# Narrower scatter window, half-group message pipeline and earlier slot refill in the edge loops of a raw two-layer GNN kernel

A Trainium2 kernel in raw Bass, reviewed for correctness before it was run.

## The reference

~~~python
import numpy as np
import jax
import jax.numpy as jnp
def _softmax(x, axis=-1):
    return jax.nn.softmax(x, axis=axis)
def _gelu(x):
    return jax.nn.gelu(x, approximate=True)
def _silu(x):
    return jax.nn.silu(x)
def _sigmoid(x):
    return jax.nn.sigmoid(x)
def _layernorm(x, axis=-1, eps=1e-05):
    m = jnp.mean(x, axis=axis, keepdims=True)
    v = jnp.var(x, axis=axis, keepdims=True)
    return (x - m) / jnp.sqrt(v + eps)
def _scatter_add(tgt, idx, src, axis=0):
    return tgt.at[idx].add(src)
def _segment_sum(src, seg, n):
    return jax.ops.segment_sum(src, seg, n)
kernel_name = 'mk_gnn_preln_d2_gnn_r32_e87aa8'
def setup_inputs(seed: int=0):
    np.random.seed(seed)
    _w = jnp.asarray
    def _rec_inputs():
        import jax
        import jax.numpy as jnp
        _gk = jax.random.key(seed)
        x = -0.0001006 + 1 * jax.random.normal(jax.random.fold_in(_gk, 1), (3125, 96), jnp.float32)
        _s = jax.random.randint(jax.random.fold_in(_gk, 2), (25000,), 0, 3125, jnp.int32)
        _d = jax.random.randint(jax.random.fold_in(_gk, 3), (25000,), 0, 3125, jnp.int32)
        _loop = jnp.arange(3125, dtype=jnp.int32)
        src = jnp.concatenate([_s, _d, _loop])
        dst = jnp.concatenate([_d, _s, _loop])
        _o = jnp.argsort(dst, stable=True)
        src = src[_o]
        dst = dst[_o]
        edge_attr_32 = 0.000196303 + 1.00016 * jax.random.normal(jax.random.fold_in(_gk, 11), (53125, 32), jnp.float32)
        return (x, src, dst, edge_attr_32)
    x, src, dst, edge_attr_32 = _rec_inputs()
    def _L0_gnn_setup():
        import jax, jax.numpy as jnp
        import numpy as np
        N_NODES = 50000
        DEGREE = 16
        N_EDGES = N_NODES * DEGREE
        D_FEAT = 96
        def _make_edge_index():
            dst = jnp.repeat(jnp.arange(N_NODES, dtype=jnp.int64), DEGREE)
            off = jnp.tile(jnp.arange(1, DEGREE + 1, dtype=jnp.int64), N_NODES)
            src = (dst + off) % N_NODES
            return jnp.stack([src, dst], axis=0)
        key = jax.random.key(seed)
        kx, kw, kb = jax.random.split(key, 3)
        x = jax.random.normal(kx, (N_NODES, D_FEAT), dtype=jnp.float32)
        W = jax.random.normal(kw, (D_FEAT, D_FEAT), dtype=jnp.float32) * (1.0 / np.sqrt(D_FEAT))
        B = jax.random.normal(kb, (D_FEAT, D_FEAT), dtype=jnp.float32) * (1.0 / np.sqrt(D_FEAT))
        edge_index = _make_edge_index()
        return {'x': x, 'edge_index': edge_index, 'W': W, 'B': B}
    _L0_gnn_all = _L0_gnn_setup()
    _L0_gnn_in = {k: v for k, v in _L0_gnn_all.items() if k in ('W', 'B')}
    del _L0_gnn_all
    def _L1_gnn_setup():
        import jax, jax.numpy as jnp
        import numpy as np
        N_NODES = 50000
        N_EDGES = 25000
        IN_DIM = 96
        OUT_DIM = 96
        EDGE_DIM = 32
        BN_EPS = 1e-05
        key = jax.random.key(seed)
        ks = jax.random.split(key, 12)
        x = jax.random.normal(ks[0], (N_NODES, IN_DIM), dtype=jnp.float32)
        edge_index = jax.random.randint(ks[1], (2, N_EDGES), 0, N_NODES, dtype=jnp.int64)
        edge_attr = jax.random.normal(ks[2], (N_EDGES, EDGE_DIM), dtype=jnp.float32)
        We = jax.random.normal(ks[3], (EDGE_DIM, IN_DIM), dtype=jnp.float32) / np.sqrt(EDGE_DIM)
        be = jnp.zeros((IN_DIM,), dtype=jnp.float32)
        W1 = jax.random.normal(ks[4], (IN_DIM, OUT_DIM), dtype=jnp.float32) / np.sqrt(IN_DIM)
        b1 = jnp.zeros((OUT_DIM,), dtype=jnp.float32)
        W2 = jax.random.normal(ks[5], (OUT_DIM, OUT_DIM), dtype=jnp.float32) / np.sqrt(OUT_DIM)
        b2 = jnp.zeros((OUT_DIM,), dtype=jnp.float32)
        gamma = jnp.ones((OUT_DIM,), dtype=jnp.float32)
        beta = jnp.zeros((OUT_DIM,), dtype=jnp.float32)
        return {'x': x, 'edge_index': edge_index, 'edge_attr': edge_attr, 'We': We, 'be': be, 'W1': W1, 'b1': b1, 'W2': W2, 'b2': b2, 'gamma': gamma, 'beta': beta}
    _L1_gnn_all = _L1_gnn_setup()
    _L1_gnn_in = {k: v for k, v in _L1_gnn_all.items() if k in ('We', 'be', 'W1', 'b1', 'W2', 'b2', 'gamma', 'beta')}
    del _L1_gnn_all
    return {'x': x, 'src': src, 'dst': dst, 'edge_attr_32': edge_attr_32, 'L0_gnn_W': _L0_gnn_in['W'], 'L0_gnn_B': _L0_gnn_in['B'], 'L1_gnn_We': _L1_gnn_in['We'], 'L1_gnn_be': _L1_gnn_in['be'], 'L1_gnn_W1': _L1_gnn_in['W1'], 'L1_gnn_b1': _L1_gnn_in['b1'], 'L1_gnn_W2': _L1_gnn_in['W2'], 'L1_gnn_b2': _L1_gnn_in['b2'], 'L1_gnn_gamma': _L1_gnn_in['gamma'], 'L1_gnn_beta': _L1_gnn_in['beta']}
def reference(x, src, dst, edge_attr_32, L0_gnn_W, L0_gnn_B, L1_gnn_We, L1_gnn_be, L1_gnn_W1, L1_gnn_b1, L1_gnn_W2, L1_gnn_b2, L1_gnn_gamma, L1_gnn_beta):
    import jax
    import jax.numpy as jnp
    def _L0_gnn_ref(x, edge_index, W, B):
        import jax, jax.numpy as jnp
        import numpy as np
        N_NODES = 50000
        DEGREE = 16
        N_EDGES = N_NODES * DEGREE
        D_FEAT = 96
        def _make_edge_index():
            dst = jnp.repeat(jnp.arange(N_NODES, dtype=jnp.int64), DEGREE)
            off = jnp.tile(jnp.arange(1, DEGREE + 1, dtype=jnp.int64), N_NODES)
            src = (dst + off) % N_NODES
            return jnp.stack([src, dst], axis=0)
        num_nodes = x.shape[0]
        src, dst = (edge_index[0], edge_index[1])
        msg = x[src]
        agg = jax.ops.segment_sum(msg, dst, num_segments=num_nodes)
        deg = jax.ops.segment_sum(jnp.ones(src.shape[0], dtype=x.dtype), dst, num_segments=num_nodes)
        deg = jnp.where(deg == 0, jnp.ones_like(deg), deg)
        neighbor_term = agg / deg[:, None] @ W.T
        self_term = x @ B.T
        return neighbor_term + self_term
    def _L1_gnn_ref(x, edge_index, edge_attr, We, be, W1, b1, W2, b2, gamma, beta):
        import jax, jax.numpy as jnp
        import numpy as np
        N_NODES = 50000
        N_EDGES = 25000
        IN_DIM = 96
        OUT_DIM = 96
        EDGE_DIM = 32
        BN_EPS = 1e-05
        src = edge_index[0]
        dst = edge_index[1]
        msg = jax.nn.relu(x[src] + edge_attr @ We + be)
        aggr = jax.ops.segment_sum(msg, dst, num_segments=x.shape[0])
        h = x + aggr
        h = jax.nn.relu(h @ W1 + b1) @ W2 + b2
        mean = jnp.mean(h, axis=0)
        var = jnp.mean(jnp.square(h - mean), axis=0)
        h = (h - mean) * jax.lax.rsqrt(var + BN_EPS) * gamma + beta
        return jax.nn.relu(h)
    edge_index = jnp.stack([src, dst])
    h = jnp.maximum(_layernorm(x, axis=-1), 0.0)
    x = x + _L0_gnn_ref(h, edge_index, L0_gnn_W, L0_gnn_B)
    h = jnp.maximum(_layernorm(x, axis=-1), 0.0)
    x = x + _L1_gnn_ref(h, edge_index, edge_attr_32, L1_gnn_We, L1_gnn_be, L1_gnn_W1, L1_gnn_b1, L1_gnn_W2, L1_gnn_b2, L1_gnn_gamma, L1_gnn_beta)
    return x
_drawn_inputs = setup_inputs
def setup_inputs(seed=0):
    import zlib
    import numpy as np
    out = dict(_drawn_inputs(seed))
    spreads = {'L1_gnn_be': (0.0, 0.1),
     'L1_gnn_b1': (0.0, 2.0),
     'L1_gnn_b2': (0.0, 2.0),
     'L1_gnn_gamma': (1.0, 0.2),
     'L1_gnn_beta': (0.0, 0.1)}
    factors = {}
    for name, (base, spread) in spreads.items():
        noise = np.random.default_rng([zlib.crc32(name.encode()), seed]).standard_normal(out[name].shape)
        drawn = base * np.exp(spread * noise) if base else spread * noise
        out[name] = jnp.asarray(drawn.astype(out[name].dtype))
    for name, factor in factors.items():
        out[name] = (out[name] * factor).astype(out[name].dtype)
    return out
~~~

## The kernel before

This version passed the check below.

~~~python
import concourse.bass as bass
from concourse import mybir
from contextlib import ExitStack
N_NODES = 3125
FEAT = 96
EDGE_FEAT = 32
N_EDGES = 53125
TILE = 128
TILES_PER_GROUP = 8
GROUP = TILE * TILES_PER_GROUP
N_GROUPS = -(-N_EDGES // GROUP)
N_TILES = N_GROUPS * TILES_PER_GROUP
PADDED_EDGES = N_TILES * TILE
LAST_TILE = (N_EDGES - 1) // TILE
LAST_ROWS = N_EDGES - LAST_TILE * TILE
SLOTS = 4
ROUNDS = N_GROUPS // SLOTS
WINDOW = 128
N_WINDOWS = -(-N_NODES // WINDOW)
PARTS = 125
PART_SPANS = ((0, 112), (112, PARTS))
BLOCKS = N_NODES // PARTS
ROW = FEAT + 1
BANK = 512
CHUNK_BLOCKS = BANK // ROW
N_CHUNKS = BLOCKS // CHUNK_BLOCKS
CHUNK_NODES = CHUNK_BLOCKS * PARTS
ROUNDS_PER_CHUNK = 3
CHUNK_ROUNDS = [(c * ROUNDS_PER_CHUNK, min((c + 1) * ROUNDS_PER_CHUNK, ROUNDS)) for c in range(N_CHUNKS)]
HALVES = [(0, (CHUNK_BLOCKS + 1) // 2), ((CHUNK_BLOCKS + 1) // 2, CHUNK_BLOCKS)]
EPS = 1e-5
assert N_GROUPS == SLOTS * ROUNDS and BLOCKS * PARTS == N_NODES and LAST_TILE == N_TILES - 1
assert N_CHUNKS * CHUNK_BLOCKS == BLOCKS and CHUNK_ROUNDS[-1][1] == ROUNDS
def chunk_blocks(c):
    return slice(c * CHUNK_BLOCKS, (c + 1) * CHUNK_BLOCKS)
def gnn_two_layers(nc, x, src, dst, dst_grouped, edge_attr, w_neigh, w_self, w_edge, b_edge,
                   w1, b1, w2, b2, gamma, beta, out):
    fp32 = mybir.dt.float32
    i32 = mybir.dt.int32
    ALU = mybir.AluOpType
    ACT = mybir.ActivationFunctionType
    AX = mybir.AxisListType.X
    tables = [nc.dram_tensor(f"feature_table{layer}", (N_NODES, FEAT), fp32, kind="Internal").ap()
              for layer in range(2)]
    def node_major(array):
        return array.rearrange("(b p) f -> p b f", p=PARTS)
    with ExitStack() as ctx:
        def sb(name, shape, dt=fp32):
            return ctx.enter_context(nc.sbuf_tensor(name, shape, dt))
        def sem(name):
            return ctx.enter_context(nc.semaphore(name))
        x_sb = sb("x_sb", [PARTS, BLOCKS, FEAT])
        x_mid = sb("x_mid", [PARTS, BLOCKS, FEAT])
        h = sb("h", [PARTS, BLOCKS, FEAT])
        block_stats = sb("block_stats", [PARTS, BLOCKS, 6])
        mean_var = sb("mean_var", [PARTS, BLOCKS, 2])
        rstd = sb("rstd", [PARTS, BLOCKS])
        degree = sb("degree", [PARTS, BLOCKS])
        hT = sb("hT", [FEAT, N_NODES])
        r1T = sb("r1T", [FEAT, N_NODES])
        h2T = sb("h2T", [FEAT, N_NODES])
        sums = [sb(f"sums{layer}", [ROW, N_NODES + WINDOW]) for layer in range(2)]
        src_idx = sb("src_idx", [TILE, N_TILES + SLOTS * TILES_PER_GROUP], i32)
        slot_idx = sb("slot_idx", [TILE, SLOTS, TILES_PER_GROUP], i32)
        dst_i = sb("dst_i", [TILE, N_TILES], i32)
        dst_f = sb("dst_f", [TILE, N_TILES])
        dst_rel = sb("dst_rel", [TILE, N_TILES])
        dst_pass = sb("dst_pass", [TILE, TILES_PER_GROUP])
        grp_i = sb("grp_i", [N_GROUPS, GROUP], i32)
        grp_min = sb("grp_min", [N_GROUPS, 1])
        grp_max = sb("grp_max", [N_GROUPS, 1])
        grp_odd = sb("grp_odd", [N_GROUPS, 4])
        grp_diag = sb("grp_diag", [N_GROUPS, N_GROUPS])
        starts_i = sb("starts_i", [1, N_GROUPS], i32)
        odd_i = sb("odd_i", [1, 1], i32)
        columns_i = sb("columns_i", [TILE, TILE], i32)
        columns_f = sb("columns_f", [TILE, TILE])
        windows_i = sb("windows_i", [TILE, N_WINDOWS], i32)
        windows_f = sb("windows_f", [TILE, N_WINDOWS])
        part_i = sb("part_i", [TILE, 1], i32)
        part_f = sb("part_f", [TILE, 1])
        identity = sb("identity", [TILE, TILE])
        ones = sb("ones", [N_GROUPS, TILE])
        rows = sb("rows", [TILE, SLOTS, TILES_PER_GROUP, ROW])
        onehot = sb("onehot", [TILE, TILES_PER_GROUP, WINDOW])
        message = sb("message", [TILE, TILES_PER_GROUP, FEAT])
        edges = sb("edges", [EDGE_FEAT + 1, SLOTS, GROUP])
        gate_in = sb("gate_in", [1, 1], i32)
        gate_out = sb("gate_out", [1, 1], i32)
        w_neigh_sb = sb("w_neigh_sb", [ROW, ROW])
        w_self_sb = sb("w_self_sb", [FEAT, FEAT])
        w_edge_sb = sb("w_edge_sb", [EDGE_FEAT + 1, FEAT])
        w1_sb = sb("w1_sb", [FEAT, FEAT])
        w2_sb = sb("w2_sb", [FEAT, FEAT])
        vectors = sb("vectors", [FEAT, 4])
        bn_parts = sb("bn_parts", [FEAT, 2 * N_CHUNKS, 6])
        bn = sb("bn", [FEAT, 2])
        bn_scale = sb("bn_scale", [FEAT, 1])
        bn_shift = sb("bn_shift", [FEAT, 1])
        eps_col = sb("eps_col", [TILE, 1])
        psum = ctx.enter_context(nc.psum_tensor("psum", [TILE, 8, BANK], fp32))
        columns_ps = psum[:, 0, 2 * WINDOW:3 * WINDOW]
        starts_ps = psum[:, 0, WINDOW:WINDOW + N_GROUPS]
        odd_ps = psum[:, 0, WINDOW + N_GROUPS:WINDOW + N_GROUPS + 1]
        half_tiles = TILES_PER_GROUP // 2
        edge_ps = [psum[:, 1 + half, 0:half_tiles * FEAT] for half in range(2)]
        def node_ps(c, width):
            return psum[0:PARTS, 3 + c, 0:CHUNK_BLOCKS * width].rearrange("p (b f) -> p b f", f=width)
        def half_columns(c, half):
            b0, b1_ = HALVES[half]
            return slice(c * CHUNK_NODES + b0 * PARTS, c * CHUNK_NODES + b1_ * PARTS)
        def half_ps(bank, half):
            b0, b1_ = HALVES[half]
            return psum[0:FEAT, bank, 0:(b1_ - b0) * PARTS]
        T_BANKS = (3, 4, 5, 6)
        x_loaded = [sem(f"x_loaded{c}") for c in range(N_CHUNKS)]
        src_loaded = sem("src_loaded")
        dst_loaded = sem("dst_loaded")
        grp_loaded = sem("grp_loaded")
        weights_loaded = sem("weights_loaded")
        edges_loaded = [sem(f"edges_loaded{k}") for k in range(SLOTS)]
        gathered = [sem(f"gathered{k}") for k in range(SLOTS)]
        numbers_made = sem("numbers_made")
        borders_made = sem("borders_made")
        consts_made = sem("consts_made")
        dve_step = sem("dve_step")
        gate_passed = sem("gate_passed")
        slot_ready = sem("slot_ready")
        var_ready = sem("var_ready")
        std_ready = sem("std_ready")
        h_ready = sem("h_ready")
        table_written = [sem(f"table_written{layer}") for layer in range(2)]
        transposed = sem("transposed")
        hT_copied = sem("hT_copied")
        self_done = sem("self_done")
        self_added = sem("self_added")
        diag_ready = sem("diag_ready")
        starts_done = sem("starts_done")
        routing_ready = sem("routing_ready")
        onehot_ready = sem("onehot_ready")
        scattered = sem("scattered")
        pass_shifted = sem("pass_shifted")
        pass_onehot = sem("pass_onehot")
        pass_scattered = sem("pass_scattered")
        sums_done = sem("sums_done")
        neigh_done = sem("neigh_done")
        edge_terms = sem("edge_terms")
        summed = sem("summed")
        message_ready = sem("message_ready")
        hT_summed = sem("hT_summed")
        mm1_done = sem("mm1_done")
        r1_ready = sem("r1_ready")
        mm2_done = sem("mm2_done")
        h2_ready = sem("h2_ready")
        bn_var = sem("bn_var")
        bn_std = sem("bn_std")
        bn_ready = sem("bn_ready")
        resultT_ready = sem("resultT_ready")
        result_done = sem("result_done")
        out_ready = sem("out_ready")
        out_written = sem("out_written")
        b1_col, b2_col, gamma_col, beta_col = (vectors[:, i:i + 1] for i in range(4))
        N_WEIGHTS = 10
        block = ctx.enter_context(nc.Block())
        @block.sync
        def _(sp):
            for c in range(N_CHUNKS):
                for p0, p1 in PART_SPANS:
                    sp.dma_start(x_sb[p0:p1, chunk_blocks(c)],
                                 node_major(x)[p0:p1, chunk_blocks(c)]).then_inc(x_loaded[c], 16)
            for layer in range(2):
                for c in range(N_CHUNKS):
                    sp.wait_ge(h_ready, layer * N_CHUNKS + c + 1)
                    for p0, p1 in PART_SPANS:
                        sp.dma_start(node_major(tables[layer])[p0:p1, chunk_blocks(c)],
                                     h[p0:p1, chunk_blocks(c)]).then_inc(table_written[layer], 16)
                if layer == 0:
                    sp.wait_ge(consts_made, 1)
                    for k in range(SLOTS):
                        sp.dma_start(edges[0:EDGE_FEAT, k, :], edge_attr[k]).then_inc(edges_loaded[k], 16)
            with sp.Fori(1, ROUNDS) as r:
                for k in range(SLOTS):
                    sp.wait_ge(edge_terms, (r - 1) * SLOTS + k + 1)
                    sp.dma_start(edges[0:EDGE_FEAT, k, :],
                                 edge_attr[bass.ds(r * SLOTS + k, 1)].rearrange("g f e -> (g f) e")
                                 ).then_inc(edges_loaded[k], 16)
            for c in range(N_CHUNKS):
                sp.wait_ge(out_ready, c + 1)
                for p0, p1 in PART_SPANS:
                    sp.dma_start(node_major(out)[p0:p1, chunk_blocks(c)],
                                 x_mid[p0:p1, chunk_blocks(c)]).then_inc(out_written, 16)
            for written in (*table_written, out_written):
                sp.wait_ge(written, 32 * N_CHUNKS)
        @block.gpsimd
        def _(pool):
            nc.gpsimd.iota(columns_i[:], pattern=[[1, TILE]], base=0, channel_multiplier=0)
            nc.gpsimd.iota(windows_i[:], pattern=[[WINDOW, N_WINDOWS]], base=0, channel_multiplier=0)
            nc.gpsimd.iota(part_i[:], pattern=[[0, 1]], base=0, channel_multiplier=1)
            nc.gpsimd.drain().then_inc(numbers_made, 1)
            nc.gpsimd.memset(gate_in[:], 0).then_inc(gate_passed, 1)
            for layer in range(2):
                pool.wait_ge(table_written[layer], 32 * N_CHUNKS)
                with pool.Fori(0, ROUNDS) as r:
                    for k in range(SLOTS):
                        if k % 2 == 0:
                            pool.wait_ge(gate_passed, (layer * N_GROUPS + r * SLOTS + k) // 2 + 1)
                            pool.wait_ge(slot_ready, layer * N_GROUPS + r * SLOTS + k + 2)
                            nc.gpsimd.tensor_tensor(gate_out[:], gate_in[:], gate_in[:],
                                                    ALU.add).then_inc(gate_passed, 1)
                        for j in range(TILES_PER_GROUP):
                            nc.gpsimd.indirect_dma_start(
                                out=rows[:, k, j, 0:FEAT], out_offset=None, in_=tables[layer],
                                in_offset=bass.IndirectOffsetOnAxis(ap=slot_idx[:, k, j:j + 1], axis=0),
                            ).then_inc(gathered[k], 16)
        @block.vector
        def _(dve):
            steps = [0]
            def chained(instruction):
                steps[0] += 1
                instruction.then_inc(dve_step, 1)
                dve.wait_ge(dve_step, steps[0])
            def statistics(features, c):
                blocks = range(c * CHUNK_BLOCKS, (c + 1) * CHUNK_BLOCKS)
                for b in blocks:
                    last = nc.vector.bn_stats(block_stats[:, b], features[:, b])
                chained(last)
                for b in blocks:
                    last = nc.vector.bn_aggr(mean_var[:, b], block_stats[:, b])
                last.then_inc(var_ready, 1)
            def normalise(features, c, layer):
                here = chunk_blocks(c)
                dve.wait_ge(std_ready, layer * N_CHUNKS + c + 1)
                nc.vector.reciprocal(rstd[:, here], rstd[:, here])
                for b in range(c * CHUNK_BLOCKS, (c + 1) * CHUNK_BLOCKS):
                    last = nc.vector.tensor_scalar(h[:, b], features[:, b], mean_var[:, b, 0:1], 0.0,
                                                   ALU.subtract, ALU.max)
                chained(last)
                for b in range(c * CHUNK_BLOCKS, (c + 1) * CHUNK_BLOCKS):
                    last = nc.vector.tensor_scalar(h[:, b], h[:, b], rstd[:, b:b + 1], None, ALU.mult)
                last.then_inc(h_ready, 1)
            nc.vector.memset(eps_col[:], EPS).then_inc(consts_made, 1)
            for c in range(N_CHUNKS):
                dve.wait_ge(x_loaded[c], 32)
                statistics(x_sb, c)
                if c > 0:
                    normalise(x_sb, c - 1, 0)
            normalise(x_sb, N_CHUNKS - 1, 0)
            dve.wait_ge(src_loaded, 32)
            nc.vector.tensor_copy(slot_idx[:].rearrange("p s t -> p (s t)"),
                                  src_idx[:, 0:SLOTS * TILES_PER_GROUP]).then_inc(slot_ready, SLOTS)
            chained(nc.vector.memset(w_neigh_sb[:], 0.0))
            nc.vector.memset(w_neigh_sb[FEAT:ROW, FEAT:ROW], 1.0).then_inc(borders_made, 1)
            nc.vector.memset(ones[:], 1.0)
            nc.vector.memset(rows[:, :, :, FEAT:ROW], 1.0)
            nc.vector.memset(sums[0][:], 0.0)
            nc.vector.memset(sums[1][:], 0.0)
            dve.wait_ge(numbers_made, 1)
            nc.vector.tensor_copy(windows_f[:], windows_i[:])
            nc.vector.tensor_copy(columns_ps, columns_i[:])
            nc.vector.tensor_copy(columns_f[:], columns_i[:])
            chained(nc.vector.tensor_copy(part_f[:], part_i[:]))
            nc.vector.tensor_scalar(identity[:], columns_f[:], part_f[:], None, ALU.is_equal)
            chained(nc.vector.memset(edges[EDGE_FEAT:, :, :], 1.0))
            nc.vector.drain().then_inc(consts_made, 1)
            dve.wait_ge(grp_loaded, 16)
            nc.vector.tensor_reduce(grp_min[:], grp_i[:], AX, ALU.min)
            nc.vector.tensor_reduce(grp_max[:], grp_i[:], AX, ALU.max)
            chained(nc.vector.memset(grp_odd[:], 0.0))
            for c in range(N_CHUNKS - 1):
                nc.vector.tensor_scalar(grp_odd[:, 1:2], part_f[0:N_GROUPS], float(CHUNK_ROUNDS[c][1] * SLOTS),
                                        float(CHUNK_NODES), ALU.is_ge, ALU.mult)
                chained(nc.vector.drain())
                chained(nc.vector.tensor_tensor(grp_odd[:, 0:1], grp_odd[:, 0:1], grp_odd[:, 1:2], ALU.add))
            chained(nc.vector.tensor_tensor(grp_odd[:, 2:3], grp_min[:], grp_odd[:, 0:1], ALU.is_lt))
            chained(nc.vector.tensor_tensor(grp_odd[:, 3:4], grp_max[:], grp_min[:], ALU.subtract))
            chained(nc.vector.tensor_scalar(grp_odd[:, 3:4], grp_odd[:, 3:4], float(WINDOW), None, ALU.is_ge))
            chained(nc.vector.tensor_tensor(grp_odd[:, 3:4], grp_odd[:, 3:4], grp_odd[:, 2:3], ALU.add))
            nc.vector.tensor_scalar(grp_diag[:], identity[0:N_GROUPS, 0:N_GROUPS], grp_min[:], None,
                                    ALU.mult).then_inc(diag_ready, 1)
            dve.wait_ge(dst_loaded, 16)
            chained(nc.vector.tensor_copy(dst_f[:], dst_i[:]))
            chained(nc.vector.memset(dst_f[:, LAST_TILE:], -1e6))
            chained(nc.vector.tensor_copy(dst_f[0:LAST_ROWS, LAST_TILE:], dst_i[0:LAST_ROWS, LAST_TILE:]))
            dve.wait_ge(starts_done, 1)
            nc.vector.tensor_tensor(
                dst_rel[:].rearrange("p (g t) -> p g t", t=TILES_PER_GROUP),
                dst_f[:].rearrange("p (g t) -> p g t", t=TILES_PER_GROUP),
                starts_ps.rearrange("p (g o) -> p g o", o=1).to_broadcast(
                    [TILE, N_GROUPS, TILES_PER_GROUP]), ALU.subtract)
            nc.vector.tensor_copy(starts_i[:], starts_ps[0:1])
            chained(nc.vector.tensor_copy(odd_i[:], odd_ps[0:1]))
            nc.vector.drain().then_inc(routing_ready, 1)
            for c in range(N_CHUNKS):
                dve.wait_ge(self_done, c + 1)
                nc.vector.tensor_tensor(x_mid[:, chunk_blocks(c)], x_sb[:, chunk_blocks(c)], node_ps(c, FEAT),
                                        ALU.add).then_inc(self_added, 1)
            def make_onehot(dst_of_edge):
                shape = [TILE, TILES_PER_GROUP, WINDOW]
                return nc.vector.tensor_tensor(
                    onehot[:], columns_ps.rearrange("p (o n) -> p o n", o=1).to_broadcast(shape),
                    dst_of_edge.rearrange("p (t o) -> p t o", o=1).to_broadcast(shape), ALU.is_equal)
            def add_edge_terms(group, k, r):
                dve.wait_ge(gathered[k], (ROUNDS + r + 1) * 16 * TILES_PER_GROUP)
                dve.wait_ge(edge_terms, group + 1)
                for half in range(2):
                    tiles = slice(half * half_tiles, (half + 1) * half_tiles)
                    last = nc.vector.tensor_tensor(
                        message[:, tiles], rows[:, k, tiles, 0:FEAT],
                        edge_ps[half].rearrange("p (t f) -> p t f", f=FEAT), ALU.add)
                last.then_inc(summed, 1)
            def add_window(layer, start):
                window = sums[layer][:, bass.ds(start, WINDOW)]
                nc.vector.tensor_tensor(window, window, psum[0:ROW, 0, 0:WINDOW], ALU.add)
            def scatter_group(layer, r, k, general):
                group = r * SLOTS + k
                group_tiles = bass.ds(group * TILES_PER_GROUP, TILES_PER_GROUP)
                if not general:
                    start = dve.value_load(starts_i[0:1, bass.ds(group, 1)], min_val=0, max_val=N_NODES - 1)
                    make_onehot(dst_rel[:, group_tiles]).then_inc(onehot_ready, 1)
                if layer == 1:
                    add_edge_terms(group, k, r)
                if not general:
                    dve.wait_ge(scattered, layer * N_GROUPS + group + 1)
                    add_window(layer, start)
                else:
                    with dve.Fori(0, N_WINDOWS) as w:
                        passes = (layer * N_GROUPS + group) * N_WINDOWS + w
                        nc.vector.tensor_tensor(
                            dst_pass[:], dst_f[:, group_tiles],
                            windows_f[:, bass.ds(w, 1)].to_broadcast([TILE, TILES_PER_GROUP]),
                            ALU.subtract).then_inc(pass_shifted, 1)
                        dve.wait_ge(pass_shifted, passes + 1)
                        make_onehot(dst_pass[:]).then_inc(pass_onehot, 1)
                        dve.wait_ge(pass_scattered, passes + 1)
                        add_window(layer, w * WINDOW)
                nc.vector.tensor_copy(
                    slot_idx[:, k, :],
                    src_idx[:, bass.ds((group + SLOTS) * TILES_PER_GROUP, TILES_PER_GROUP)]
                ).then_inc(slot_ready, 1)
            def finish_chunk(layer, c):
                chained(nc.vector.drain())
                if layer == 0:
                    sums_ready_c = nc.vector.drain()
                    sums_ready_c.then_inc(sums_done, 1)
                    here = chunk_blocks(c)
                    dve.wait_ge(neigh_done, c + 1)
                    chained(nc.vector.tensor_scalar(degree[:, here], node_ps(c, ROW)[:, :, FEAT], 1.0, None, ALU.max))
                    chained(nc.vector.reciprocal(degree[:, here], degree[:, here]))
                    for b in range(CHUNK_BLOCKS):
                        node_b = c * CHUNK_BLOCKS + b
                        last = nc.vector.scalar_tensor_tensor(
                            x_mid[:, node_b], node_ps(c, ROW)[:, b, 0:FEAT], degree[:, node_b:node_b + 1],
                            x_mid[:, node_b], ALU.mult, ALU.add)
                    chained(last)
                    statistics(x_mid, c)
                    if c == 0:
                        dve.wait_ge(table_written[0], 32 * N_CHUNKS)
                        dve.wait_ge(transposed, 2 * N_CHUNKS)
                    normalise(x_mid, c, 1)
                else:
                    dve.wait_ge(hT_copied, 4 * N_CHUNKS)
                    here = slice(c * CHUNK_NODES, (c + 1) * CHUNK_NODES)
                    nc.vector.tensor_tensor(hT[:, here], hT[:, here], sums[1][0:FEAT, here],
                                            ALU.add).then_inc(hT_summed, 1)
                    for half in range(2):
                        dve.wait_ge(mm2_done, 2 * c + half + 1)
                        cols = h2T[:, half_columns(c, half)]
                        chained(nc.vector.tensor_scalar(cols, half_ps(5 + half, half), b2_col, None, ALU.add))
                        nc.vector.bn_stats(bn_parts[:, 2 * c + half, :], cols).then_inc(h2_ready, 1)
            odd = dve.value_load(odd_i[0:1, 0:1], min_val=0, max_val=2 * N_GROUPS)
            dve.wait_ge(weights_loaded, 16 * N_WEIGHTS)
            def run_layer(layer, general):
                if general:
                    with dve.Fori(0, ROUNDS) as r:
                        for k in range(SLOTS):
                            scatter_group(layer, r, k, general=True)
                    for c in range(N_CHUNKS):
                        finish_chunk(layer, c)
                else:
                    for c, (r0, r1) in enumerate(CHUNK_ROUNDS):
                        with dve.Fori(r0, r1) as r:
                            for k in range(SLOTS):
                                scatter_group(layer, r, k, general=False)
                        finish_chunk(layer, c)
            for layer in range(2):
                before = steps[0]
                with dve.If(odd):
                    run_layer(layer, general=True)
                after = steps[0]
                steps[0] = before
                with dve.Else():
                    run_layer(layer, general=False)
                assert steps[0] == after
            dve.wait_ge(h2_ready, 2 * N_CHUNKS)
            nc.vector.bn_aggr(bn[:], bn_parts[:].rearrange("f c s -> f (c s)")).then_inc(bn_var, 1)
            dve.wait_ge(bn_std, 1)
            chained(nc.vector.reciprocal(bn_scale[:], bn_scale[:]))
            chained(nc.vector.tensor_tensor(bn_scale[:], bn_scale[:], gamma_col, ALU.mult))
            chained(nc.vector.tensor_tensor(bn_shift[:], bn[:, 0:1], bn_scale[:], ALU.mult))
            nc.vector.tensor_tensor(bn_shift[:], beta_col, bn_shift[:], ALU.subtract).then_inc(bn_ready, 1)
            for c in range(N_CHUNKS):
                dve.wait_ge(result_done, c + 1)
                nc.vector.tensor_tensor(x_mid[:, chunk_blocks(c)], x_mid[:, chunk_blocks(c)],
                                        node_ps(c, FEAT), ALU.add).then_inc(out_ready, 1)
        @block.scalar
        def _(act):
            act.dma_start(src_idx[:, 0:N_TILES], src).then_inc(src_loaded, 16)
            act.dma_start(src_idx[:, N_TILES:], src[:, 0:SLOTS * TILES_PER_GROUP]).then_inc(src_loaded, 16)
            act.dma_start(grp_i[:], dst_grouped).then_inc(grp_loaded, 16)
            act.dma_start(dst_i[:], dst).then_inc(dst_loaded, 16)
            def deviations(layer, c):
                act.wait_ge(var_ready, layer * N_CHUNKS + c + 1)
                nc.scalar.activation(rstd[:, chunk_blocks(c)], mean_var[:, chunk_blocks(c), 1], ACT.Sqrt,
                                     bias=eps_col[0:PARTS]).then_inc(std_ready, 1)
            def copy_transposed(layer):
                for n in range(2 * N_CHUNKS):
                    c, half = divmod(n, 2)
                    act.wait_ge(transposed, layer * 2 * N_CHUNKS + n + 1)
                    nc.scalar.copy(hT[:, half_columns(c, half)],
                                   half_ps(T_BANKS[n % 4], half)).then_inc(hT_copied, 1)
            act.wait_ge(consts_made, 1)
            for c in range(N_CHUNKS):
                deviations(0, c)
            for dst_ap, src_ap in ((w_self_sb[:], w_self), (w_edge_sb[0:EDGE_FEAT], w_edge),
                                   (w_edge_sb[EDGE_FEAT:], b_edge), (w1_sb[:], w1), (w2_sb[:], w2),
                                   (b1_col, b1), (b2_col, b2), (gamma_col, gamma), (beta_col, beta)):
                act.dma_start(dst_ap, src_ap).then_inc(weights_loaded, 16)
            act.wait_ge(borders_made, 1)
            act.dma_start(w_neigh_sb[0:FEAT, 0:FEAT], w_neigh).then_inc(weights_loaded, 16)
            copy_transposed(0)
            for c in range(N_CHUNKS):
                deviations(1, c)
            act.wait_ge(self_done, N_CHUNKS)
            copy_transposed(1)
            def relu_messages(group):
                act.wait_ge(summed, group + 1)
                nc.scalar.activation(message[:], message[:], ACT.Relu).then_inc(message_ready, 1)
            def hidden_layer(c):
                for half in range(2):
                    act.wait_ge(mm1_done, 2 * c + half + 1)
                    nc.scalar.activation(r1T[:, half_columns(c, half)], half_ps(3 + half, half), ACT.Relu,
                                         bias=b1_col).then_inc(r1_ready, 1)
            act.wait_ge(routing_ready, 1)
            odd = act.value_load(odd_i[0:1, 0:1], min_val=0, max_val=2 * N_GROUPS)
            act.wait_ge(weights_loaded, 16 * N_WEIGHTS)
            with act.If(odd):
                with act.Fori(0, N_GROUPS) as group:
                    relu_messages(group)
                for c in range(N_CHUNKS):
                    hidden_layer(c)
            with act.Else():
                for c, (r0, r1) in enumerate(CHUNK_ROUNDS):
                    with act.Fori(r0 * SLOTS, r1 * SLOTS) as group:
                        relu_messages(group)
                    hidden_layer(c)
            act.wait_ge(bn_var, 1)
            nc.scalar.activation(bn_scale[:], bn[:, 1:2], ACT.Sqrt, bias=eps_col[0:FEAT]).then_inc(bn_std, 1)
            act.wait_ge(bn_ready, 1)
            act.wait_ge(mm2_done, 2 * N_CHUNKS)
            for c in range(N_CHUNKS):
                here = slice(c * CHUNK_NODES, (c + 1) * CHUNK_NODES)
                nc.scalar.activation(r1T[:, here], h2T[:, here], ACT.Relu, bias=bn_shift[:],
                                     scale=bn_scale[:]).then_inc(resultT_ready, 1)
        @block.tensor
        def _(pe):
            def transpose_h(layer):
                for n in range(2 * N_CHUNKS):
                    c, half = divmod(n, 2)
                    b0, b1_ = HALVES[half]
                    pe.wait_ge(h_ready, layer * N_CHUNKS + c + 1)
                    if n >= 4:
                        pe.wait_ge(hT_copied, layer * 2 * N_CHUNKS + n - 3)
                    for b in range(b0, b1_):
                        last = nc.tensor.transpose(
                            half_ps(T_BANKS[n % 4], half)[:, (b - b0) * PARTS:(b - b0 + 1) * PARTS],
                            h[:, c * CHUNK_BLOCKS + b, :], identity[0:PARTS, 0:PARTS])
                    last.then_inc(transposed, 1)
            pe.wait_ge(consts_made, 2)
            transpose_h(0)
            pe.wait_ge(diag_ready, 1)
            nc.tensor.matmul(starts_ps, ones[:], grp_diag[:], start=True, stop=True)
            nc.tensor.matmul(odd_ps, ones[:], grp_odd[:, 3:4], start=True, stop=True).then_inc(starts_done, 1)
            pe.wait_ge(weights_loaded, 16 * N_WEIGHTS)
            pe.wait_ge(hT_copied, 2 * N_CHUNKS)
            for c in range(N_CHUNKS):
                for b in range(CHUNK_BLOCKS):
                    first = (c * CHUNK_BLOCKS + b) * PARTS
                    last = nc.tensor.matmul(node_ps(c, FEAT)[:, b, :], hT[:, first:first + PARTS], w_self_sb[:],
                                            start=True, stop=True)
                last.then_inc(self_done, 1)
            def scatter(width, lhs, counter):
                for j in range(TILES_PER_GROUP):
                    last = nc.tensor.matmul(psum[0:width, 0, 0:WINDOW], lhs(j), onehot[:, j, :],
                                            start=(j == 0), stop=(j == TILES_PER_GROUP - 1))
                last.then_inc(counter, 1)
            def scatter_group(layer, r, k, general):
                group = r * SLOTS + k
                if layer == 0:
                    lhs, lhs_there = (lambda j: rows[:, k, j, :]), (gathered[k], (r + 1) * 16 * TILES_PER_GROUP)
                else:
                    pe.wait_ge(edges_loaded[k], (r + 1) * 16)
                    for j in range(TILES_PER_GROUP):
                        half, place = divmod(j, half_tiles)
                        last = nc.tensor.matmul(edge_ps[half][:, place * FEAT:(place + 1) * FEAT],
                                                edges[:, k, j * TILE:(j + 1) * TILE], w_edge_sb[:],
                                                start=True, stop=True)
                    last.then_inc(edge_terms, 1)
                    lhs, lhs_there = (lambda j: message[:, j, :]), (message_ready, group + 1)
                width = ROW if layer == 0 else FEAT
                if not general:
                    pe.wait_ge(*lhs_there)
                    pe.wait_ge(onehot_ready, layer * N_GROUPS + group + 1)
                    scatter(width, lhs, scattered)
                else:
                    with pe.Fori(0, N_WINDOWS) as w:
                        pe.wait_ge(*lhs_there)
                        pe.wait_ge(pass_onehot, (layer * N_GROUPS + group) * N_WINDOWS + w + 1)
                        scatter(width, lhs, pass_scattered)
            def finish_chunk(layer, c):
                if layer == 0:
                    pe.wait_ge(sums_done, c + 1)
                    for b in range(CHUNK_BLOCKS):
                        first = (c * CHUNK_BLOCKS + b) * PARTS
                        last = nc.tensor.matmul(node_ps(c, ROW)[:, b, :], sums[0][:, first:first + PARTS],
                                                w_neigh_sb[:], start=True, stop=True)
                    last.then_inc(neigh_done, 1)
                else:
                    pe.wait_ge(hT_summed, c + 1)
                    for half in range(2):
                        nc.tensor.matmul(half_ps(3 + half, half), w1_sb[:], hT[:, half_columns(c, half)],
                                         start=True, stop=True).then_inc(mm1_done, 1)
                    for half in range(2):
                        pe.wait_ge(r1_ready, 2 * c + half + 1)
                        if c > 0:
                            pe.wait_ge(h2_ready, 2 * c)
                        nc.tensor.matmul(half_ps(5 + half, half), w2_sb[:], r1T[:, half_columns(c, half)],
                                         start=True, stop=True).then_inc(mm2_done, 1)
            pe.wait_ge(routing_ready, 1)
            odd = pe.value_load(odd_i[0:1, 0:1], min_val=0, max_val=2 * N_GROUPS)
            pe.wait_ge(self_added, N_CHUNKS)
            for layer in range(2):
                if layer == 1:
                    transpose_h(1)
                    pe.wait_ge(hT_copied, 4 * N_CHUNKS)
                with pe.If(odd):
                    with pe.Fori(0, ROUNDS) as r:
                        for k in range(SLOTS):
                            scatter_group(layer, r, k, general=True)
                    for c in range(N_CHUNKS):
                        finish_chunk(layer, c)
                with pe.Else():
                    for c, (r0, r1) in enumerate(CHUNK_ROUNDS):
                        with pe.Fori(r0, r1) as r:
                            for k in range(SLOTS):
                                scatter_group(layer, r, k, general=False)
                        finish_chunk(layer, c)
            for c in range(N_CHUNKS):
                pe.wait_ge(resultT_ready, c + 1)
                for b in range(CHUNK_BLOCKS):
                    first = (c * CHUNK_BLOCKS + b) * PARTS
                    last = nc.tensor.transpose(node_ps(c, FEAT)[:, b, :], r1T[:, first:first + PARTS],
                                               identity[0:FEAT, 0:FEAT])
                last.then_inc(result_done, 1)
def kernel(x, src, dst, edge_attr_32, L0_gnn_W, L0_gnn_B, L1_gnn_We, L1_gnn_be, L1_gnn_W1, L1_gnn_b1,
           L1_gnn_W2, L1_gnn_b2, L1_gnn_gamma, L1_gnn_beta):
    import numpy as np
    import concourse.bacc as bacc
    from concourse.bass_utils import run_bass_kernel_spmd
    pad = PADDED_EDGES - N_EDGES
    src_p = np.pad(np.asarray(src), (0, pad))
    dst_p = np.pad(np.asarray(dst), (0, pad), mode="edge")
    edge_p = np.pad(np.asarray(edge_attr_32), ((0, pad), (0, 0)))
    arrays = {
        "x": np.asarray(x),
        "src": src_p.reshape(N_TILES, TILE).T,
        "dst": dst_p.reshape(N_TILES, TILE).T,
        "dst_grouped": dst_p.reshape(N_GROUPS, GROUP),
        "edge_attr": edge_p.reshape(N_GROUPS, GROUP, EDGE_FEAT).transpose(0, 2, 1),
        "w_neigh": np.asarray(L0_gnn_W).T,
        "w_self": np.asarray(L0_gnn_B).T,
        "w_edge": np.asarray(L1_gnn_We),
        "b_edge": np.asarray(L1_gnn_be).reshape(1, FEAT),
        "w1": np.asarray(L1_gnn_W1),
        "b1": np.asarray(L1_gnn_b1).reshape(FEAT, 1),
        "w2": np.asarray(L1_gnn_W2),
        "b2": np.asarray(L1_gnn_b2).reshape(FEAT, 1),
        "gamma": np.asarray(L1_gnn_gamma).reshape(FEAT, 1),
        "beta": np.asarray(L1_gnn_beta).reshape(FEAT, 1),
    }
    arrays = {name: np.ascontiguousarray(a) for name, a in arrays.items()}
    nc = bacc.Bacc("TRN2", target_bir_lowering=False, num_devices=1)
    args = [nc.dram_tensor(name, a.shape, mybir.dt.from_np(a.dtype), kind="ExternalInput").ap()
            for name, a in arrays.items()]
    out = nc.dram_tensor("out", (N_NODES, FEAT), mybir.dt.float32, kind="ExternalOutput").ap()
    gnn_two_layers(nc, *args, out)
    result = run_bass_kernel_spmd(nc, [arrays], core_ids=[0])
    return result.results[0]["out"]
~~~

## The change

The scatter window drops from 128 to 80 node columns, since a group of 1024 sorted edges touches only about 60 nodes, so the one-hot build, the scatter matmuls and the window add all shrink. The PSUM constants in bank 0 are pinned to offsets based on `TILE`, so they no longer move with the window. In layer 1 the message is produced, passed through Relu and consumed in two halves, so VectorE, ScalarE and TensorE overlap within a group. The gather slot is also released in layer 1 as soon as the edge sums have read it, instead of after the scatter.

~~~diff
--- before.py
+++ after.py
@@ -14,9 +14,9 @@
 LAST_TILE = (N_EDGES - 1) // TILE
 LAST_ROWS = N_EDGES - LAST_TILE * TILE
 SLOTS = 4
 ROUNDS = N_GROUPS // SLOTS
-WINDOW = 128
+WINDOW = 80
 N_WINDOWS = -(-N_NODES // WINDOW)
 PARTS = 125
 PART_SPANS = ((0, 112), (112, PARTS))
 BLOCKS = N_NODES // PARTS
@@ -98,11 +98,11 @@
         bn_scale = sb("bn_scale", [FEAT, 1])
         bn_shift = sb("bn_shift", [FEAT, 1])
         eps_col = sb("eps_col", [TILE, 1])
         psum = ctx.enter_context(nc.psum_tensor("psum", [TILE, 8, BANK], fp32))
-        columns_ps = psum[:, 0, 2 * WINDOW:3 * WINDOW]
-        starts_ps = psum[:, 0, WINDOW:WINDOW + N_GROUPS]
-        odd_ps = psum[:, 0, WINDOW + N_GROUPS:WINDOW + N_GROUPS + 1]
+        columns_ps = psum[:, 0, 2 * TILE:2 * TILE + WINDOW]
+        starts_ps = psum[:, 0, TILE:TILE + N_GROUPS]
+        odd_ps = psum[:, 0, TILE + N_GROUPS:TILE + N_GROUPS + 1]
         half_tiles = TILES_PER_GROUP // 2
         edge_ps = [psum[:, 1 + half, 0:half_tiles * FEAT] for half in range(2)]
         def node_ps(c, width):
             return psum[0:PARTS, 3 + c, 0:CHUNK_BLOCKS * width].rearrange("p (b f) -> p b f", f=width)
@@ -255,9 +255,9 @@
             nc.vector.memset(sums[0][:], 0.0)
             nc.vector.memset(sums[1][:], 0.0)
             dve.wait_ge(numbers_made, 1)
             nc.vector.tensor_copy(windows_f[:], windows_i[:])
-            nc.vector.tensor_copy(columns_ps, columns_i[:])
+            nc.vector.tensor_copy(columns_ps, columns_i[:, 0:WINDOW])
             nc.vector.tensor_copy(columns_f[:], columns_i[:])
             chained(nc.vector.tensor_copy(part_f[:], part_i[:]))
             nc.vector.tensor_scalar(identity[:], columns_f[:], part_f[:], None, ALU.is_equal)
             chained(nc.vector.memset(edges[EDGE_FEAT:, :, :], 1.0))
@@ -303,23 +303,29 @@
                 dve.wait_ge(gathered[k], (ROUNDS + r + 1) * 16 * TILES_PER_GROUP)
                 dve.wait_ge(edge_terms, group + 1)
                 for half in range(2):
                     tiles = slice(half * half_tiles, (half + 1) * half_tiles)
-                    last = nc.vector.tensor_tensor(
+                    nc.vector.tensor_tensor(
                         message[:, tiles], rows[:, k, tiles, 0:FEAT],
-                        edge_ps[half].rearrange("p (t f) -> p t f", f=FEAT), ALU.add)
-                last.then_inc(summed, 1)
+                        edge_ps[half].rearrange("p (t f) -> p t f", f=FEAT), ALU.add).then_inc(summed, 1)
             def add_window(layer, start):
                 window = sums[layer][:, bass.ds(start, WINDOW)]
                 nc.vector.tensor_tensor(window, window, psum[0:ROW, 0, 0:WINDOW], ALU.add)
+            def refill_slot(group, k):
+                nc.vector.tensor_copy(
+                    slot_idx[:, k, :],
+                    src_idx[:, bass.ds((group + SLOTS) * TILES_PER_GROUP, TILES_PER_GROUP)]
+                ).then_inc(slot_ready, 1)
             def scatter_group(layer, r, k, general):
                 group = r * SLOTS + k
                 group_tiles = bass.ds(group * TILES_PER_GROUP, TILES_PER_GROUP)
                 if not general:
                     start = dve.value_load(starts_i[0:1, bass.ds(group, 1)], min_val=0, max_val=N_NODES - 1)
                     make_onehot(dst_rel[:, group_tiles]).then_inc(onehot_ready, 1)
                 if layer == 1:
                     add_edge_terms(group, k, r)
+                    if not general:
+                        refill_slot(group, k)
                 if not general:
                     dve.wait_ge(scattered, layer * N_GROUPS + group + 1)
                     add_window(layer, start)
                 else:
@@ -332,12 +338,10 @@
                         dve.wait_ge(pass_shifted, passes + 1)
                         make_onehot(dst_pass[:]).then_inc(pass_onehot, 1)
                         dve.wait_ge(pass_scattered, passes + 1)
                         add_window(layer, w * WINDOW)
-                nc.vector.tensor_copy(
-                    slot_idx[:, k, :],
-                    src_idx[:, bass.ds((group + SLOTS) * TILES_PER_GROUP, TILES_PER_GROUP)]
-                ).then_inc(slot_ready, 1)
+                if layer == 0 or general:
+                    refill_slot(group, k)
             def finish_chunk(layer, c):
                 chained(nc.vector.drain())
                 if layer == 0:
                     sums_ready_c = nc.vector.drain()
@@ -432,10 +436,12 @@
                 deviations(1, c)
             act.wait_ge(self_done, N_CHUNKS)
             copy_transposed(1)
             def relu_messages(group):
-                act.wait_ge(summed, group + 1)
-                nc.scalar.activation(message[:], message[:], ACT.Relu).then_inc(message_ready, 1)
+                for half in range(2):
+                    tiles = slice(half * half_tiles, (half + 1) * half_tiles)
+                    act.wait_ge(summed, 2 * group + half + 1)
+                    nc.scalar.activation(message[:, tiles], message[:, tiles], ACT.Relu).then_inc(message_ready, 1)
             def hidden_layer(c):
                 for half in range(2):
                     act.wait_ge(mm1_done, 2 * c + half + 1)
                     nc.scalar.activation(r1T[:, half_columns(c, half)], half_ps(3 + half, half), ACT.Relu,
@@ -487,36 +493,40 @@
                     first = (c * CHUNK_BLOCKS + b) * PARTS
                     last = nc.tensor.matmul(node_ps(c, FEAT)[:, b, :], hT[:, first:first + PARTS], w_self_sb[:],
                                             start=True, stop=True)
                 last.then_inc(self_done, 1)
-            def scatter(width, lhs, counter):
+            def scatter(width, lhs, counter, halfway=None):
                 for j in range(TILES_PER_GROUP):
+                    if halfway and j == half_tiles:
+                        pe.wait_ge(*halfway)
                     last = nc.tensor.matmul(psum[0:width, 0, 0:WINDOW], lhs(j), onehot[:, j, :],
                                             start=(j == 0), stop=(j == TILES_PER_GROUP - 1))
                 last.then_inc(counter, 1)
             def scatter_group(layer, r, k, general):
                 group = r * SLOTS + k
                 if layer == 0:
                     lhs, lhs_there = (lambda j: rows[:, k, j, :]), (gathered[k], (r + 1) * 16 * TILES_PER_GROUP)
+                    halfway = None
                 else:
                     pe.wait_ge(edges_loaded[k], (r + 1) * 16)
                     for j in range(TILES_PER_GROUP):
                         half, place = divmod(j, half_tiles)
                         last = nc.tensor.matmul(edge_ps[half][:, place * FEAT:(place + 1) * FEAT],
                                                 edges[:, k, j * TILE:(j + 1) * TILE], w_edge_sb[:],
                                                 start=True, stop=True)
                     last.then_inc(edge_terms, 1)
-                    lhs, lhs_there = (lambda j: message[:, j, :]), (message_ready, group + 1)
+                    lhs, lhs_there = (lambda j: message[:, j, :]), (message_ready, 2 * group + 1)
+                    halfway = (message_ready, 2 * group + 2)
                 width = ROW if layer == 0 else FEAT
                 if not general:
                     pe.wait_ge(*lhs_there)
                     pe.wait_ge(onehot_ready, layer * N_GROUPS + group + 1)
-                    scatter(width, lhs, scattered)
+                    scatter(width, lhs, scattered, halfway)
                 else:
                     with pe.Fori(0, N_WINDOWS) as w:
                         pe.wait_ge(*lhs_there)
                         pe.wait_ge(pass_onehot, (layer * N_GROUPS + group) * N_WINDOWS + w + 1)
-                        scatter(width, lhs, pass_scattered)
+                        scatter(width, lhs, pass_scattered, halfway)
             def finish_chunk(layer, c):
                 if layer == 0:
                     pe.wait_ge(sums_done, c + 1)
                     for b in range(CHUNK_BLOCKS):
~~~

## The check

The check is the build for the chip, then a run in the instruction-level simulator with its race detector on. The run must end, and the outputs must be finite and agree with the reference within bounds. The ways it can end:

A. it passes
B. a data race: two accesses to the same memory (SBUF, PSUM or DRAM) that nothing orders, a PSUM bank conflict among them
C. a semaphore race: a wait that different increments can meet, or an increment or clear that is not ordered with a wait and can change what the wait sees
D. deadlock or hang: instructions wait on each other for ever, whether the build finds the cycle, the simulator stops, or the run times out
E. NaN or inf turns up in an output or on the way
F. wrong values: finite, but they differ from the reference by more than the check allows
G. a read of memory that was never written or still holds another tile's data, or an access out of bounds
H. the build refuses the kernel: no space, an operand or instruction that the hardware rules do not allow, or a check of the builder such as low-precision accumulation
I. the chip stops the program with an error

## The review, before the run

**Early slot release (least trusted).** In layer 1 on the fast path, `refill_slot` now runs before `dve.wait_ge(scattered, ...)`. Its `slot_ready` increment lets Pool gather into `rows[:, k]` again.
- The only layer 1 readers of `rows` are the two `tensor_tensor` adds just before it on the same engine. TensorE reads `message` there, not `rows`.
- A later VectorE instruction's increment covers earlier reads elsewhere in the passing code. `add_window` reads bank 0 with no increment, and the following `make_onehot(...).then_inc(onehot_ready, 1)` releases TensorE to overwrite it.
- `slot_idx[:, k, :]` is rewritten after `dve.wait_ge(gathered[k], (ROUNDS + r + 1) * 16 * TILES_PER_GROUP)`, so the gathers that read it have landed.
- The next gathers on `gathered[k]` cannot start before that wait has passed, so increments of two rounds do not mix.
- There is one refill per group on every path: early for layer 1 fast, and `if layer == 0 or general` for the rest. Pool's `group + 2` test still means slots k and k+1 are free.
- The last refill reads columns 440 to 447 of 448.

**Half-group counts.** `summed` rises by 2 per group. ScalarE waits for `2 * group + half + 1`, which is 2g+1 and then 2g+2. `message_ready` rises by 2, and TensorE waits for 2g+1 before j=0 and 2g+2 before j=4. Both reach 104 after 52 groups. Each semaphore has one incrementing engine. The general path repeats monotone waits, which is harmless.

**`message`.** The halves are disjoint byte ranges per partition. The next group's VectorE write follows `wait_ge(scattered, ...)`. TensorE reaches that increment only after 2g+2, so both Relu writes and all eight matmul reads are ordered before it.

**`edge_ps` (banks 1 and 2).** TensorE rewrites them for g+1 only after scatter g. That followed both Relus, hence both VectorE reads. The first four scatter matmuls can overlap VectorE's read of bank 2, but they write bank 0.

**Bank 0.** Scatter uses columns 0–79, starts 128–179, odd 180 and columns 256–335, with no overlap. `make_onehot` finishes before scatter through `onehot_ready`, and `add_window` runs after `scattered`. The moved refill touches SBUF only. A semaphore wait inside the accumulation group leaves its start flag alone. Layer 1 still reads row 96 of columns 0–79, which layer 0 wrote with width 97.

**`sums` read after write.** Consecutive windows overlap. The chain `add_window(g)`, then `onehot_ready(g+1)`, then `scattered(g+1)`, then `add_window(g+1)` still orders them. `finish_chunk` opens with a chained drain, which covers the last window.

**Window size.** Mean degree is 17, so 1024 edges span about 60 nodes with a deviation near 2. Over 52 groups the widest should be about 66, below 80. A wider group would set `odd` through `float(WINDOW)` and take the general path, so values would stay right. The dynamic end is at most 3124+80=3204 of 3205. The general path has 40 windows ending at 3200.

**Shapes.** `columns_i[:, 0:WINDOW]` matches `columns_ps`. `identity` still comes from the full 128-wide `columns_f`. `onehot` is [128, 8, 80], and N=80 fits a bank. SBUF use falls.

**Deadlock.** TensorE issues the edge terms before waiting for messages. VectorE waits for `gathered` and `edge_terms`, neither of which needs the current scatter. ScalarE's loop has the same group ranges as before. The chained step counts do not change in either branch.

**Build.** `2 * group` puts the integer on the left of a loop expression, where the old code multiplied on the right. Left addition (`ROUNDS + r`) was already used, so refusal is unlikely.

**Numerics.** Each sum adds the same terms in the same order.

Chances: A 92%, B 2.5%, C 1%, D 1%, E 0.5%, F 1%, G 0.5%, H 1%, I 0.5%.

Forecast: A

## The result

The version passed the check.

## Which parts matter

Each of these was run through the same check:

- the change without its part at lines 18 to 104 (from `WINDOW = 128`) of the kernel before: passed the check
- the change without its part at lines 259 to 310 (from `nc.vector.tensor_copy(columns_ps, columns_i[:])`) of the kernel before: was refused by the build ("AssertionError: tensor_copy free size mismatch: AP[0] has 80 elements per partition, AP[1] has 128 elements per partition /   line 606, in kernel: gnn_two_layers(nc, *args, out) /   line 215, in gnn_two_layers: @block.vector")
- the change without its part at lines 336 to 437 (from `nc.vector.tensor_copy(`) of the kernel before: failed with a data race ("RaceCondition: Single-core race (core 0) / READ(message) without proper synchronization with prior op WRITE(message) which is DVE instruction #445, but this READ is only synchronized with DVE instructions through #444. / Prior Instruction I-2227 : DVE TensorTensor out=[dt.float32@message_set+384:[[768, 128], [1, 384]]] in=[dt.float32@rows_set+388:[[3104, 128], [97, 4], [1, 96]], dt.float32@psum_set+1024:[[4096, 128], [1, 384]]] op=AluOpType.add  update:S[summed]++1")

## Why

**Half-group handshake on `message`.** This is the place where the runs decide. Each of the two adds carries `.then_inc(summed, 1)`, so group g raises `summed` from 2g to 2g+2. ScalarE waits for `2 * group + half + 1`, which is 2g+1 before the first four tiles and 2g+2 before the last four. Its two Relus raise `message_ready` by the same amounts. TensorE waits for 2g+1 before tile 0 and, through `halfway`, for 2g+2 before tile 4. Both semaphores end at 104 after 52 groups.

The run without lines 336 to 437 restores the old ScalarE wait, `act.wait_ge(summed, group + 1)`, with a Relu over all of `message`. At group 0 that wait is for 1, and the first add alone meets it. The detector names the outcome: the read is "only synchronized with DVE instructions through #444", while #445 writes `message_set+384`. Offset 384 is 4 × 96, the second half. Splitting the producer's increment without rewriting the consumer's wait is therefore a data race here.

**Reuse of `message` and the edge banks.** On the fast path VectorE writes the next group's message only after `dve.wait_ge(scattered, layer * N_GROUPS + group + 1)`. TensorE makes that increment after its wait for 2g+2, so both Relus and all eight matmul reads lie before it. The next edge matmuls into banks 1 and 2 follow the same scatter in TensorE's order, and the wait for 2g+2 implies that both VectorE reads of those banks are done.

**Early slot release.** In layer 1 `rows` is read only by the two adds. `refill_slot(group, k)` comes after them on the same engine, so its `slot_ready` increment covers those reads. It rewrites `slot_idx[:, k, :]` after the wait on `gathered[k]`, so the gathers that used those indices have landed.

Each group refills once on every path: early on layer 1's fast path, otherwise through `if layer == 0 or general`. After refill g the count is g+5. Pool's wait for group G needs G+2, which means refills through G−3, and that frees the slots of groups G and G+1. Moving the refill above `add_edge_terms` would let a gather overwrite rows still to be read (not run).

**Window of 80.** Groups are flagged by `float(WINDOW)`, the same constant that sizes the window, so one wider group sends every group of both layers to the general path. A literal 128 left there would, for a group whose maximum minus minimum is 80 to 127, drop the edges past column 79 without a signal (not run). The highest dynamic end is 3124 + 80 = 3204 of 3205 columns, and 40 general windows end at 3200. In bank 0 the scatter uses columns 0–79, starts 128–179, odd 180 and the column numbers 256–335.

The run without lines 18 to 104 keeps `WINDOW = 128` and passes, so the pipeline and refill do not depend on the narrower window. The run without lines 259 to 310 stopped in the build at 80 against 128 elements. The slice `columns_i[:, 0:WINDOW]` is therefore needed, but that run never reached the halves of `add_edge_terms`.

**What is not settled.** No run isolates the early refill. Its early call is inserted after line 321 of the kernel before, outside every stated range, so by those ranges it stayed, beside the old refill, when lines 336 to 437 were put back; the reported race is on `message` in any case. Which path the inputs took was not printed. By arithmetic a group spans about 60 nodes, so the fast path is likely, and the general path with 40 windows may not have executed. Pinning the offsets to `TILE` was not tested alone. With `WINDOW`-based offsets at 80 the ranges would be 0–79, 80–131, 132 and 160–239, which are still disjoint.

## On a chip

The pass leaves the speed open: nothing shown times the half-group overlap or the earlier gathers. The early release rests on VectorE finishing the two adds before the refill's increment fires. The Trainium skill's "PSUM — Partial Sum Buffer" supports this by giving VectorE a strict FIFO queue and semaphore updates that fire when their instruction completes, but no chip run is shown.

## The review in hindsight

The forecast of A was right. The deciding steps were the half-group counts ("`summed` rises by 2 per group. ScalarE waits for `2 * group + half + 1`") and the argument that the next message write follows `scattered`, which TensorE reaches only after 2g+2. The run with the old ScalarE wait confirms that this pairing carries the ordering: it failed on exactly the second half of `message`.

The review placed least trust in the early slot release. No run tested that alone, and the one race shown lay in the handshake, so the ranking is neither confirmed nor refuted. Its worry about `2 * group` in a loop expression was settled by the build. No real flaw shows in the argument.

## What to carry to other kernels

When a producer is split into several increments, rewrite every wait on that semaphore in the same change and recount with group 0: an old wait for `group + 1` is met by the first half alone, and a read of the whole buffer then races with the second half. When a buffer is released earlier, list its readers on each path and check that the releasing increment follows the last one, and that every path still increments once per trip. When a size constant shrinks, check each copy between a tile of the old size and one of the new, because the build compares their element counts.
